# A change to a kernel

A Trainium2 kernel in raw Bass. Each change is traced through the code before it is run; then its result is given, and at the end why.

## The inputs

From the reference program:

~~~python
kernel_name = 'mk_gnn_preln_d4_gnn_r8_15e052'
~~~

The reference program's inputs, by name, type and shape:

~~~text
x: float32 [6250, 128]
src: int32 [100000]
dst: int32 [100000]
L0_gnn_W_neigh: float32 [128, 128]
L0_gnn_b_neigh: float32 [128]
L0_gnn_W_edge: float32 [128, 256]
L0_gnn_b_edge: float32 [128]
L0_gnn_W_lin: float32 [128, 256]
L0_gnn_b_lin: float32 [128]
L1_gnn_Wq: float32 [2, 128, 128]
L1_gnn_bq: float32 [2, 128]
L1_gnn_Wk: float32 [2, 128, 128]
L1_gnn_bk: float32 [2, 128]
L1_gnn_Wv: float32 [2, 128, 128]
L1_gnn_bv: float32 [2, 128]
L1_gnn_Wo: float32 [2, 128, 128]
L1_gnn_bo: float32 [2, 128]
L1_gnn_Wpos: float32 [2, 128, 128]
L1_gnn_bpos: float32 [2, 128]
L1_gnn_Wdeg: float32 [2, 1, 128]
L1_gnn_bdeg: float32 [2, 128]
L1_gnn_ln1_g: float32 [2, 128]
L1_gnn_ln1_b: float32 [2, 128]
L1_gnn_ln2_g: float32 [2, 128]
L1_gnn_ln2_b: float32 [2, 128]
L1_gnn_W1: float32 [2, 128, 512]
L1_gnn_b1: float32 [2, 512]
L1_gnn_W2: float32 [2, 512, 128]
L1_gnn_b2: float32 [2, 128]
L2_gnn_weight: float32 [128, 128]
L2_gnn_bias: float32 [128]
L3_gnn_W1: float32 [128, 128]
L3_gnn_b1: float32 [128]
L3_gnn_W2: float32 [128, 64]
L3_gnn_b2: float32 [64]
L3_gnn_Wd: float32 [64, 128]
L3_gnn_bd: float32 [128]
~~~

## The kernel

This version passes the check below. Parts that the changes do not touch are left out, as marked.

~~~python
import concourse.bass as bass
from concourse import mybir
from contextlib import ExitStack
F32 = mybir.dt.float32
F16 = mybir.dt.float16
BF16 = mybir.dt.bfloat16
U16 = mybir.dt.uint16
I32 = mybir.dt.int32
ALU = mybir.AluOpType
ACT = mybir.ActivationFunctionType
AX = mybir.AxisListType
P = 128
N, E, D = 6250, 100000, 128
HEADS, HD, FF, DZ = 8, 16, 512, 64
NT = -(-N // P)
LAST = N - (NT - 1) * P
TG = 7
# ... lines 18 to 22 left out
S4 = 4
TWIN = 64
LOWBITS = 11
PB = 16
STEPS = -(-((E - NT) // P + NT) // (2 * PB)) * 2 * PB
GROUPS = STEPS // S4
GTURNS = STEPS // PB // 4
COLS = [STEPS, EC]
PROD_COLS = [536, 504]
# ... lines 32 to 42 left out
SLOTS = 28 * STEPS // PB
# ... lines 44 to 53 left out
AW = 2 * D + 1
# ... lines 55 to 61 left out
def wait(eng, s, what, value, slot=None):
    if isinstance(value, int) and value <= 0:
        return
    eng.wait_ge(s[what] if slot is None else s[what][slot], value + s.base[what])
def gated(eng, passed):
    eng.sem_inc(passed)
class Chain:
    def __init__(self, eng, sem, per, base=0):
        self.eng, self.sem, self.per, self.base = eng, sem, per, base
    def turn(self, g):
        self.start, self.k = g * self.per + self.base, 0
    def link(self, ins):
        self.k += 1
        ins.then_inc(self.sem, 1)
        self.eng.wait_ge(self.sem, self.start + self.k)
    def end(self):
        assert self.k == self.per, (self.base, self.k, self.per)
def build(nc, a, out, debug=None):
    with ExitStack() as ctx:
# ... lines 81 to 84 left out
        tab_h = nc.dram_tensor("tab_h", (NT * P, D), F32, kind="Internal").ap()
        tab_kv = nc.dram_tensor("tab_kv", (NT * P, 2 * D), F32, kind="Internal").ap()
        tab_x = nc.dram_tensor("tab_x", (NT * P, D), F32, kind="Internal").ap()
        placed = [nc.dram_tensor(f"placed{o}", (2 * P * STEPS, 1), I32, kind="Internal").ap() for o in range(2)]
        adj_all = nc.dram_tensor("adj", ((NW + 3) * P, NT * W4), F16, kind="Internal").ap()
# ... lines 90 to 94 left out
        ACC = sb("ACC", [P, NT * AW])
        accv = {w: ACC[:, 0:NT * w].rearrange("p (t w) -> p t w", w=w) for w in (AW, L1W)}
        LISTS = sb("LISTS", [P, 6 * STEPS])
        LO, TILE, IDX = ([LISTS[:, (2 * i + o) * STEPS:(2 * i + o + 1) * STEPS] for o in range(2)] for i in range(3))
        TILE, IDX = [t.bitcast(I32) for t in TILE], [t.bitcast(I32) for t in IDX]
        EXTAB = sb("EXTAB", [P, 2 * TWIN], I32)
        EXT_TILE, EXT_GROUP = EXTAB[0:1, 0:TWIN], EXTAB[0:1, TWIN:2 * TWIN]
        SCR = sb("SCR", [P, 7296])
        ITEM = sb("ITEM", [P, 2 * W4 + 5 * (W4 + P) // 2])
        IOTA512 = sb("IOTA512", [P, W4], F16)
# ... lines 105 to 107 left out
        ZERO = sb("ZERO", [P, D])
        STAGE = sb("STAGE", [P, 4, PB], I32)
# ... lines 110 to 125 left out
        ONES16C = sb("ONES16C", [P, P], F16)[:, :]
# ... lines 127 to 131 left out
        Gn = SCR[:, 0:4 * S4 * D].rearrange("p (r s w) -> p r s w", r=4, s=S4)
        Gw = ACC[:, NT * L1W:NT * L1W + 8 * S4 * D].rearrange("p (r s w) -> p r s w", r=4, s=S4)
        OH = SCR[:, 2048:4096].rearrange("p (r s w) -> p r s w", r=4, s=S4)
        OHT = SCR[:, 4096:5120].rearrange("p (r s w) -> p r s w", r=2, s=S4)
        M = SCR[:, 5120:5120 + 2 * S4 * L1W].rearrange("p (r s w) -> p r s w", r=2, s=S4)
        PROD = SCR[:, 6656:7168].rearrange("p (s w) -> p s w", s=S4)
        EATT = SCR[:, 7168:7168 + S4 * HEADS].rearrange("p (s h) -> p s h", s=S4)
# ... lines 139 to 146 left out
        XB = ACC[:, NT * L1W:NT * L1W + TG * D].rearrange("p (t d) -> p t d", t=TG)
        XG = ACC[:, NT * L1W + TG * D:NT * L1W + 2 * TG * D].rearrange("p (t d) -> p t d", t=TG)
# ... lines 149 to 151 left out
        ROWT, SCALED, LIFTED, MIXED, NORMED, NORMT = (fourth(i) for i in range(6))
        NODES = [SCR[:, (6 + i) * W4:(7 + i) * W4] for i in range(2)]
        TILES3 = [ACC[:, i * QJ * W4 // 2:(i + 1) * QJ * W4 // 2].bitcast(F16).rearrange("p (j w) -> p j w", j=QJ) for i in range(3)]
        EXT = ACC[:, 3 * QJ * W4 // 2:3 * QJ * W4 // 2 + NW * W4]
# ... lines 156 to 158 left out
        PLACE, PLACED = PLACE.bitcast(I32), PLACED.bitcast(I32)
        LOK, DREL, KEEP = (Xf[:, i * SLOTS:(i + 1) * SLOTS] for i in range(3))
        at = 3 * SLOTS
        assert at + 3 * W4 <= NT * D
        STG = [Xf[:, at + i * W4:at + i * W4 + W4 // 2].bitcast(F16) for i in range(3)] + \
            [ITEM[:, i * W4:i * W4 + W4 // 2].bitcast(F16) for i in range(2)]
        KEPT = STG[2]
        XS = [Xf[:, at:at + TG * D].rearrange("p (t d) -> p t d", t=TG), ITEM[:, 0:TG * D].rearrange("p (t d) -> p t d", t=TG)]
        assert TG * D <= 2 * W4
# ... lines 168 to 173 stand in the diff
        LOWF, GRPF, ENDS, TILEB, LASTS, KEND, CEND = line
        at = 7 * (STEPS + 1)
        IOTAK16, KCT = SCR[:, at:at + ITEMS // 2].bitcast(F16), SCR[:, at + 710:at + 726]
        assert at + 726 <= 7296
        CLASSK, BLOCKK = (SCR[:, i * SLOTS:(i + 1) * SLOTS] for i in range(2))
        SPAREK = ACC[:, 2 * ITEMS:2 * ITEMS + SLOTS]
        at = 2 * ITEMS + SLOTS
# ... lines 181 to 186 stand in the diff
        NW2 = NT * D // 2
        part_homes = [(Qf[:, 0:NW2], Qf[:, NW2:2 * NW2], LISTS[:, 0:NW2]),
                      (Yf[:, 0:NW2], Yf[:, NW2:2 * NW2], SCR[:, 8 * W4:8 * W4 + NW2]),
                      tuple(Qf[:, i * NW2 // 2:(i + 1) * NW2 // 2] for i in range(3))]
        PARTS = [[h.bitcast(BF16) for h in homes] for homes in part_homes]
        STEPK16, GROUPK = Yf[:, 0:ITEMS // 2].bitcast(F16), Yf[:, 710:710 + ITEMS]
        at = 710 + ITEMS
        MARKS = [Yf[:, at + i * 1030:at + (i + 1) * 1030].bitcast(F16) for i in range(2)]
        at += 2 * 1030
        TURNED = [Yf[:, at + i * W4:at + (i + 1) * W4].bitcast(F16) for i in range(3)]
        assert at + 3 * W4 <= NT * D
        SCOL, JCOL = Yf[:, NT * D - 16:NT * D - 8], Yf[:, NT * D - 8:NT * D - 7]
        full = [ACC[:, i * STEPS:(i + 1) * STEPS] for i in range(15)]
        SRCI, DSTI = full[0].bitcast(I32), full[1].bitcast(I32)
        RANK, SPR, PPR, PAYA, PAYB, START128, VALS = full[2], full[3], full[4], full[5], full[6], full[7], full[8]
        RANKI, LOWI, HIGHI, CODE = (full[i].bitcast(I32) for i in range(9, 13))
        COUNTED, SUMMED = full[13], full[14]
        assert 15 * STEPS <= NT * AW
        HW = STEPS // 2 + 32
        half = [Yf[:, i * HW:(i + 1) * HW].bitcast(F16) for i in range(9)]
        EQ, BASE16, ONESC, TID, IOTAS16 = half[0:4], half[4], half[6], half[7], half[8]
        OHS = Qf[:, 0:RING * STEPS // 2].bitcast(F16).rearrange("p (r s) -> p r s", r=RING)
        OHP = Qf[:, RING * STEPS // 2:RING * STEPS // 2 + RING * P].bitcast(F16)\
# ... lines 210 to 212 left out
        APART = [SCR[:, 6720 + i * 64:6720 + (i + 1) * 64].bitcast(F16) for i in range(2)]
        half_consts = SCR[:, 5376 + STEPS:5376 + STEPS + 4 * P].bitcast(F16).rearrange("p (k s) -> p k s", s=P)
# ... lines 215 to 221 left out
        NSTI = NSTI.bitcast(I32)
        PS = ctx.enter_context(nc.psum_tensor("PS", [P, 4096], F32))
        R = [PS[:, 0:1024], PS[:, 1024:2048]]
        SUMS = PS[:, 2048:4096]
# ... lines 226 to 228 left out
        R += [SUMS[:, 0:1024], SUMS[:, 1024:2048]]
        STARTR = SUMS[:, 1536:1537]
# ... lines 231 to 235 left out
        def end_phase(eng, key):
            n = phase[key] = phase.get(key, 0) + 1
            eng.drain().then_inc(phase_done, 1)
            eng.wait_ge(phase_done, ENGINES * n)
        def end_dense(eng):
            eng.drain().then_inc(dense_done, 1)
            eng.wait_ge(dense_done, ENGINES - 1)
# ... lines 243 to 256 left out
        def over_tiles(b, n=TG):
            return b.unsqueeze(1).broadcast_to([P, n, b.shape[1]])
        def over_features(s, w=D):
            return s.unsqueeze(2).broadcast_to([P, s.shape[1], w])
        def over_heads(s):
            return s.unsqueeze(3).broadcast_to([P, s.shape[1], HEADS, HD])
# ... lines 263 to 268 left out
        sort_sems = {k: sem(v) for k, v in dict(
            equal="bucket_marked", counted="bucket_counted", startp="bucket_steps_ready", startt="starts_summed",
            based="column_bases_ready", marked="bucket_marked_again", ranked="bucket_ranked", picked="ranks_picked",
            ge="reached_ready", tiles="tiles_summed", slots="slots_ready",
# ... lines 273 to 279 left out
        sort[0].base = {k: 1 if k in ("startp", "startt", "based", "ge", "tiles", "slots", "places") else
# ... lines 281 to 284 left out
        PASSES = ["diff", "att0", "att1"]
        once = ("oh", "tr", "oht", "exp", "prod", "att", "ex", "msg", "agg")
        names = dict(oh="onehot_built", tr="onehot_transposed", oht="onehot_t_copied",
                     exp="rows_expanded", prod="products_ready", red="products_reduced", att="scores_ready",
                     ex="exp_ready", msg="messages_ready", agg="edges_summed", acc="sums_added")
        sems = {k: sem(v) for k, v in names.items()}
        sems["staged"] = [sem(f"indices_staged{u}") for u in range(4)]
        sems["gath"] = [sem(f"gathered{u}") for u in range(4)]
        def kind_of(n):
# ... lines 294 to 300 stand in the diff
        ps, base = {}, dict.fromkeys(list(sems), 0)
        for n in PASSES:
            ps[n] = Events(sems)
            ps[n].base = dict(base)
            base = {k: base[k] + v for k, v in counts_of(n).items()}
        STAGES = {
            "a": "mv sd h t tc mm hp st free", "b": "mv sd cp s t ty tc mm zt ztc z",
            "d0": "mv sd xn xt xtc pos xp pt ptc qkv kv st free att ex", "e0": "mv sd ag at atc o xn xt xtc hid gelu o2 agg_steps",
            "d1": "mv sd xn xt xtc pos xp pt ptc qkv kv st free att ex", "e1": "mv sd mv2 sd2 ag at atc o xn xt xtc hid gelu o2 agg_steps",
        }
        meaning = dict(mv="variance_ready", sd="deviation_ready", h="h_ready", t="transposed", ty="features_transposed", tc="transposed_copied", mm="product_ready", hp="table_rows",
# ... lines 312 to 314 left out
                       qkv="qkv_ready", kv="kv_rows", att="self_scores", ex="self_exp", ag="aggregate_ready",
# ... lines 316 to 319 left out
        dense, base = {}, dict.fromkeys(stage_sems, 0)
# ... lines 321 to 353 left out
        cv, base = {}, dict.fromkeys(conv_sems, 0)
# ... lines 355 to 364 left out
        def per_group(eng, body):
            n = GROUPS // 4
            for u in range(4):
                body(0, u)
            with eng.Fori(1, n - 1) as it:
                for u in range(4):
                    body(it, u)
            for u in range(4):
# ... lines 373 to 388 stand in the diff
                skip_runtime_bounds_check_because="a count of the NT buckets that start by the step, less one")
            return tiles
        TABLE = {"diff": (tab_h, D), "att0": (tab_kv, 2 * D), "att1": (tab_kv, 2 * D)}
        def tiles_of(g):
            return range(g * T4, min(NT, g * T4 + T4))
# ... lines 394 to 403 left out
        def chunk_free(eng, m):
            k, place, q = m // ((NW + 1) * NQ), m // NQ % (NW + 1), m % NQ
            if place == 1:
                eng.wait_ge(ext_summed, k * NT + (q + 1) * QJ)
            else:
                eng.wait_ge(tiles_used, (k * NW + (0 if place == 0 else place - 1)) * NQ + q + 1)
        def parts3(k, w):
            return [p.rearrange("p (t d) -> p t d", d=w) for p in PARTS[k]]
        def counts(eng, table, low, high):
            _, got = nc.values_load_multi_w_load_instructions(table, engines=(eng.engine,), min_val=low, max_val=high)
            return got
        def values(eng, table, low, high):
            _, got = nc.values_load_multi_w_load_instructions(
                table, engines=(eng.engine,), min_val=low, max_val=high,
                skip_runtime_bounds_check_because="made from counts of steps, tiles and groups")
            return got
        @block.sync
        def _(sp):
# ... lines 422 to 439 left out
            def load_x(rows, tail, first_tile, signal):
                at = first_tile * P
                sp.dma_start(rows, a["x"][at:at + rows.shape[1] * P, :].rearrange("(t p) d -> p t d", p=P)).then_inc(signal, 16)
                if tail is not None:
                    for first, last in ((0, LAST // 16 * 16), (LAST // 16 * 16, LAST)):
                        sp.dma_start(tail[first:last, :], a["x"][(NT - 1) * P + first:(NT - 1) * P + last, :])\
                            .then_inc(signal, 16)
            sp.wait_ge(ids_cleared, 1)
            for ids, dst in ((a["src"], SRCI), (a["dst"], DSTI)):
                for first, last in ((0, 112), (112, EFULL)):
                    sp.dma_start(dst[first:last, 0:EC], ids[first * EC:last * EC].rearrange("(p c) -> p c", c=EC))\
                        .then_inc(edges_in, 16)
                sp.dma_start(dst[EFULL:EFULL + 1, 0:EREST],
# ... lines 453 to 457 left out
            nil = ZERO[:, :].bitcast(F16)
            sp.dma_start(adj_all[(NW + 1) * P:(NW + 2) * P, :].rearrange("p (k w) -> p k w", w=2 * D),
                         nil.unsqueeze(1).broadcast_to([P, NT * W4 // (2 * D), 2 * D])).then_inc(places_cleared, 16)
            load_d(0)
            load_e(0)
            for o in (1, 0):
                wait(sp, sort[o], "scattered", 16 * (COLS[o] - PROD_COLS[o]))
                if o == 0:
                    wait(sp, sort[0], "slots", 1)
# ... lines 467 to 471 left out
            def store(table, src, s, ready):
                view = table.rearrange("(t p) d -> p t d", p=P)
                sp.sem_inc(s["free"])
                with sp.Fori(0, NG) as g:
                    wait(sp, s, ready, g + 1)
                    sp.dma_start(view[:, bass.ds(g * TG, TG), :], src).then_inc(s["st"], 16)
                    wait(sp, s, "st", (g + 1) * 16)
                    sp.sem_inc(s["free"])
            def stage_indices(name, o):
# ... lines 481 to 486 left out
                def load(b, u):
                    if not isinstance(b, int) or b >= 4:
                        wait(sp, s, freed, b * (PB // S4) - 3 * (PB // S4))
                    sp.dma_start(STAGE[:, u, :], IDX[o][:, bass.ds(b * PB, PB)]).then_inc(s["staged"][u], 16)
                def store_items(b):
                    places = values(sp, STORE[name][:, bass.ds(b * n, n)], 0, EXTRA + NT)
                    for k, place in enumerate(places):
                        sp.wait_ge(ad["out"], base + b * n + (k + 1))
                        sp.dma_start(adj_blocks[bass.ds(place, P * NT), :].rearrange("(p j) w -> p j w", j=NT)[:, 0:1, :],
                                     STG[k % ring].unsqueeze(1)).then_inc(stored[k % ring], 16)
# ... lines 497 to 521 left out
            def tiles(k, place, q):
# ... lines 523 to 560 left out
            for first, last in zip(cuts[:-1], cuts[1:]):
                sp.dma_start(out[(NT - 1) * P + first:(NT - 1) * P + last, :], X[first:last, NT - 1, :]).then_inc(out_done, 16)
# ... lines 563 to 565 left out
        def _(pool):
# ... lines 567 to 616 left out
            def gathers(name, o):
                s, kind = ps[name], kind_of(name)
                table, w = TABLE[name]
                freed = "msg" if kind == "att" else "agg"
                G = Gw if kind == "att" else Gn
                def block_of(it, u, first):
                    b = it * 4 + u
                    wait(pool, s, "staged", (it + 1) * 16, u)
                    gated(pool, passed)
                    for q in range(PB // S4):
                        if not (first and u == 0):
                            wait(pool, s, freed, b * (PB // S4) + (q - 3))
                            gated(pool, passed)
                        for j in range(S4):
                            nc.gpsimd.indirect_dma_start(
                                G[:, q, j, 0:w], None, table,
                                bass.IndirectOffsetOnAxis(STAGE[:, u, q * S4 + j:q * S4 + j + 1], 0))\
                                .then_inc(s["gath"][q], 16)
# ... lines 635 to 640 left out
            def split_rows():
                homes = parts3(0, D)
                steps = [0]
                def link(ins):
                    steps[0] += 1
                    ins.then_inc(split_step, 1)
                    pool.wait_ge(split_step, steps[0])
                pool.sem_inc(rows_split)
                for g in range(NG):
                    first, second, third = (p[:, g * TG:(g + 1) * TG, :] for p in homes)
# ... lines 651 to 654 left out
                    nc.gpsimd.tensor_tensor(third, XB, second, ALU.subtract).then_inc(rows_split, 1)
# ... lines 656 to 665 left out
        def _(pe):
            pe.wait_ge(const_ready, 1)
            def rank(o):
# ... lines 669 to 683 left out
                ins.then_inc(s["tiles"], 1)
# ... lines 685 to 698 left out
            def permute(o):
# ... lines 700 to 712 left out
                wait(pe, s, "slots", 1)
# ... lines 714 to 720 left out
            def transposes(dst, src, sig, w=D):
                for j in range(TG):
                    ins = nc.tensor.transpose(dst[0:w, j * P:(j + 1) * P], src(j), IDENT[:, :])
                if sig is not None:
                    ins.then_inc(sig, 1)
            def products(dst, pairs, sig):
                for j in range(TG):
                    for k, (t, w) in enumerate(pairs):
                        ins = nc.tensor.matmul(dst[:, j, :], t(j), w, start=k == 0, stop=k == len(pairs) - 1)
                if sig is not None:
# ... lines 731 to 745 left out
            for k, (dst, src) in enumerate(((R[1], LO[0]), (SUMS[:, 0:1024], LOWF), (SUMS[:, 1024:2048], GRPF))):
                for c in range(NSC):
                    ins = nc.tensor.transpose(dst[0:SCH, c * P:(c + 1) * P], src[:, c * SCH:(c + 1) * SCH], IDENT[:, :])
# ... lines 749 to 754 left out
            def over_banks(dst, n, lhs, rhs, start, stop):
                for at in range(0, n, 512):
                    top = min(n, at + 512)
                    ins = nc.tensor.matmul(dst[:, at:top], lhs, rhs(at, top), start=start, stop=stop)
# ... lines 759 to 761 left out
            over_banks(SUMS, ITEMS, ONES16C, lambda at, top: MARKS[0][:, at:top], True, True).then_inc(ad["reached"], 1)
            pe.wait_ge(ad["step"], REACH_STEPS)
            for c in range(NSC):
                pe.wait_ge(ad["marks"], c + 1)
                mark = MARKS[(c + 1) % 2]
                over_banks(SUMS, ITEMS, ONES16C[0:SCH, :], lambda at, top: mark[0:SCH, at:top], c == 0, c == NSC - 1)\
                    .then_inc(ad["marked"], 1)
            for c in range(NSC):
# ... lines 770 to 772 left out
                over_banks(SUMS, ITEMS, lists[0], lambda at, top: mark[0:SCH, at:top], c == 0, c == NSC - 1)
# ... lines 774 to 787 left out
            def edge_pass(name, o):
                s, kind = ps[name], kind_of(name)
                w = {"att": L1W, "diff": D}[kind]
                G = Gn
                restarts = PASSES.index(name)
                def transpose(it, u):
                    gi = it * 4 + u
                    wait(pe, s, "oh", gi + 1)
                    wait(pe, s, "oht", gi)
                    for j in range(S4):
                        ins = nc.tensor.transpose(R[0][:, j * P:(j + 1) * P], OH[:, u % 4, j, :], IDENT[:, :])
                    ins.then_inc(s["tr"], 1)
                def expand(it, u):
                    gi = it * 4 + u
                    tiles = step_tiles(pe, o, gi)
                    wait(pe, s, "oht", gi + 1)
                    wait(pe, s, "att", gi - 1)
                    for j in range(S4):
                        ins = nc.tensor.matmul(R[1][:, (u % 2) * 512 + j * P:(u % 2) * 512 + (j + 1) * P],
                                               OHT[:, u % 2, j, :], Qf[:, bass.ds(tiles[j] * D, D)],
                                               start=True, stop=True)
                    ins.then_inc(s["exp"], 1)
                def summed(it, u):
                    gi = it * 4 + u
                    wait(pe, s, "oh", gi + 1)
# ... lines 813 to 830 stand in the diff
                    pe.wait_ge(ad["kept"], i + 1 + restarts)
                    nc.tensor.matmul(CLASS_SUM[k % 2], OHS1[:, k % ring, :], OHD[:, k % ring, :], start=False, stop=True,
                                     skip_group_check=True).then_inc(ad["summed"], 1)
                def body(it, u):
                    gi = it * 4 + u
                    own = items_of(name, it, u)
# ... lines 837 to 845 left out
                for bank in CLASS_SUM:
                    ins = nc.tensor.matmul(bank, ONES[:, :], ZERO[:, :].unsqueeze(1).broadcast_to([P, W4 // D, D]),
# ... lines 848 to 854 left out
            edge_pass("diff", 0)
# ... lines 856 to 879 left out
            for l in range(2):
# ... lines 881 to 891 left out
                def turn(g, first=False, last=False):
# ... lines 893 to 895 left out
                    if not first:
# ... lines 897 to 907 left out
                turn(0, first=True)
# ... lines 909 to 912 left out
                edge_pass(f"att{l}", 1)
# ... lines 914 to 964 left out
                def add(g, q):
                    m = chunk(k, group_place(g), q)
                    pe.wait_ge(tiles_in[m % 3], 16 * (m // 3 + 1))
                    for j in range(QJ):
                        t = q * QJ + j
                        half = t % halves * w
                        for i, part in enumerate(rows):
                            ins = nc.tensor.matmul(banks[g % 2][half:half + w, 0:width(g)], part[:, t, :],
                                                   TILES3[m % 3][:, j, 0:width(g)], start=t < halves and i == 0,
                                                   stop=i == last and t >= NT - halves and
                                                   not (loops and t % halves < len(tiles_of(g))))
                    ins.then_inc(tiles_used, 1)
# ... lines 977 to 1057 left out
        def _(act):
# ... lines 1059 to 1065 left out
            def copied(dst, src, s, ready, done, g, k=P, how=ACT.Copy, **operands):
                wait(act, s, ready, g + 1)
                nc.scalar.activation(dst[0:k, :], src[0:k, 0:TG * D], how, **operands).then_inc(s[done], 1)
# ... lines 1069 to 1074 left out
            def lift_columns(o):
                s, n = sort[o], PROD_COLS[o] // RING
                wait(act, s, "slots", 1)
# ... lines 1078 to 1094 left out
            for dst, src in zip(TURNED, (R[1], SUMS[:, 0:1024], SUMS[:, 1024:2048])):
                nc.scalar.activation(dst[0:SCH, :], src[0:SCH, :], ACT.Copy).then_inc(ad["copied"], 1)
# ... lines 1097 to 1105 left out
            def edge_pass(name):
                s, kind = ps[name], kind_of(name)
# ... lines 1108 to 1127 left out
                def body(it, u):
                    gi = it * 4 + u
                    before = (it, u - 1) if u else (it - 1, 3)
                    wait(act, s, "att", gi + 1)
                    if kind == "att":
                        wait(act, s, "agg", gi - 1)
                        nc.scalar.activation(M[:, u % 2, :, D:D + HEADS], EATT[:, :, :], ACT.Exp)\
                            .then_inc(s["ex"], 1)
                    else:
                        nc.scalar.activation(M[:, u % 2, :, 0:D], PROD[:, :, :], ACT.Abs).then_inc(s["msg"], 1)
# ... lines 1138 to 1156 left out
                if passes < 2:
                    last = base + sum(per) * STEPS // PB
                    act.wait_ge(ad["kept"], last + passes + 1)
                    act.wait_ge(stored[2], 16 * (used + turn * (STEPS // PB)))
# ... lines 1161 to 1193 left out
            for l in range(2):
# ... lines 1195 to 1198 left out
                def self_exp(g):
                    wait(act, s, "att", g + 1)
# ... lines 1201 to 1278 left out
        def _(dve):
# ... lines 1280 to 1302 left out
            def rank(o):
                s, c, m = sort[o], COLS[o], chain[o]
                h = c // 2
                def equal(t, what):
                    V.tensor_scalar(EQ[t % 4][:, 0:c], TID[:, 0:c], float(t), None, ALU.is_equal).then_inc(s[what], 1)
# ... lines 1308 to 1345 left out
                wait(dve, s, "tiles", 1)
# ... lines 1347 to 1360 left out
                dve.sem_inc(s["slots"])
                first = PROD_COLS[o]
                m.link(V.scalar_tensor_tensor(PLACE[:, first:c], LOWI[:, first:c], float(STEPS), HIGHI[:, first:c],
                                              ALU.mult, ALU.add))
                V.tensor_tensor(PLACE[:, first:c], PLACE[:, first:c], APPENDIX[:, first:c], ALU.min).then_inc(s["places"], 1)
# ... lines 1366 to 1423 left out
            V.tensor_copy(CEND[0:1, 0:STEPS], TILE[0][0:1, :]).then_inc(ad["row"], 1)
            V.tensor_single_scalar(KEND[:, 0:STEPS].bitcast(I32), IDX[0][:, :], W4 - 1, ALU.bitwise_and)
            c.link(V.tensor_single_scalar(LASTS[:, 0:STEPS].bitcast(I32), IDX[0][:, :], W4.bit_length() - 1,
                                          ALU.logical_shift_right))
            V.tensor_copy(LOWF[:, 0:STEPS], KEND[:, 0:STEPS].bitcast(I32))
            V.tensor_scalar(ENDS[:, 0:STEPS], LO[0][:, :], 0.0, float(NW - 1), ALU.is_lt, ALU.mult)
            V.tensor_scalar(GRPF[:, 0:STEPS], LASTS[:, 0:STEPS].bitcast(I32), float(W4), None, ALU.mult)                .then_inc(ad["row"], 1)
            dve.wait_ge(ad["row"], 2)
            c.link(V.tensor_tensor(ENDS[:, 0:STEPS], ENDS[:, 0:STEPS], LASTS[:, 0:STEPS].bitcast(I32), ALU.max))
            c.link(V.memset(TILEB[:, STEPS:STEPS + 1], float(NT)))
            dve.wait_ge(ad["spread"], 1)
            c.link(copied(TILEB[:, 0:STEPS].rearrange("p (k n) -> p k n", k=2), halves(R[0], STEPS)))
            c.link(V.tensor_tensor(LASTS[:, 0:STEPS], TILEB[:, 1:STEPS + 1], TILEB[:, 0:STEPS], ALU.subtract))
            c.link(V.scalar_tensor_tensor(ENDS[:, 0:STEPS], LASTS[:, 0:STEPS], float(NW - 1), ENDS[:, 0:STEPS],
                                          ALU.mult, ALU.max))
            dve.wait_ge(ad["iotas"], 7)
            V.scalar_tensor_tensor(KEND[:, 0:STEPS], TILEB[:, 0:STEPS], float(NW - 1), ENDS[:, 0:STEPS], ALU.mult, ALU.add)
            V.memset(LOK[:, ITEMS:SLOTS], -1.0)
            c.link(V.memset(DREL[:, ITEMS:SLOTS], -1.0))
# ... lines 1443 to 1445 left out
            V.tensor_copy(IOTA512[:, :], IOTAK[:, 0:W4])
# ... lines 1447 to 1450 left out
            def mark(k):
                if k >= 2:
                    dve.wait_ge(ad["marked"], k - 1)
                dst = MARKS[(k + 1) % 2]
                V.tensor_scalar(dst[0:SCH, 0:ITEMS], IOTAK16[0:SCH, 0:ITEMS], KCT[0:SCH, k:k + 1], None, ALU.is_gt)\
# ... lines 1456 to 1458 left out
            c.link(copied(REACHED, SUMS[:, 0:ITEMS]))
# ... lines 1460 to 1462 left out
            c.link(V.scalar_tensor_tensor(GROUPK, REACHED, -float(NW - 1), IOTAK, ALU.mult, ALU.add))
            dve.wait_ge(ad["marked"], NSC)
            V.tensor_copy(STEPK16[:, 0:ITEMS], SUMS[:, 0:ITEMS])
            c.link(V.scalar_tensor_tensor(GROUPK, GROUPK, float(NW - 1), SUMS[:, 0:ITEMS], ALU.add, ALU.subtract))
# ... lines 1467 to 1477 left out
            c.link(V.scalar_tensor_tensor(BLOCKK[:, 0:ITEMS], GROUPK, float(P * NT), REACHED, ALU.mult, ALU.add))
# ... lines 1479 to 1482 left out
            c.link(V.scalar_tensor_tensor(FULL16[:, 0:ITEMS], AGE[:, 0:ITEMS], float(CHUNK - 1), KEEP[:, 0:ITEMS],
                                          ALU.is_equal, ALU.mult))
            c.link(V.tensor_tensor_scan(NTH[:, 0:ITEMS], FULL16[:, 0:ITEMS], FULL16[:, 0:ITEMS], float(EXTRA), ALU.add, ALU.max))
            V.tensor_tensor(KEEP[:, 0:ITEMS], KEEP[:, 0:ITEMS], FULL16[:, 0:ITEMS], ALU.subtract)
            V.copy_predicated(BLOCKK[:, 0:ITEMS], FULL16[:, 0:ITEMS].bitcast(U16), NTH[:, 0:ITEMS])
            c.link(V.tensor_tensor(CODED[:, 0:ITEMS], CLASSK[:, 0:ITEMS], FULL16[:, 0:ITEMS], ALU.mult))
            c.link(V.scalar_tensor_tensor(CODED[:, 0:ITEMS], NTH[:, 0:ITEMS], SLOTID, CODED[:, 0:ITEMS], ALU.is_equal, ALU.mult))
            V.tensor_reduce(CODE1, CODED[:, 0:ITEMS], AX.X, ALU.add).then_inc(ad["coded"], 1)
            c.link(V.scalar_tensor_tensor(SPAREK, BLOCKK, -1.0, SPAREK, ALU.mult, ALU.add))
# ... lines 1492 to 1497 stand in the diff
                at = {"diff": 32, "att0": 32, "att1": 64}[n]
                V.tensor_copy(STORE[n][:, 0:count], SPAREK[at:at + 1, base:base + count])
            for k in range(2, NSC):
                pick(k)
            dve.wait_ge(ad["picked"], NSC)
            c.link(copied(LOK[:, 0:ITEMS], SUMS[:, 0:ITEMS]))
            c.link(V.scalar_tensor_tensor(DREL[:, 0:ITEMS], GROUPK, -float(W4), PS[:, 0:ITEMS], ALU.mult, ALU.add))
# ... lines 1505 to 1510 left out
            def layer_norm(c, s, n, src, dst, what=None, g=None):
# ... lines 1512 to 1521 left out
                for j in range(TG):
                    ins = V.tensor_scalar(dst[:, j, :], src(j), MV[:, j, 0:1], RSTD[:, j:j + 1],
                                          ALU.subtract, ALU.mult)
# ... lines 1525 to 1528 left out
            def turn_of(t, g):
                return t[:, bass.ds(g * TG, TG), :]
            def tile_in(t, g):
                return lambda j: t[:, bass.ds(g * TG + j, 1), :].rearrange("p t d -> p (t d)")
# ... lines 1533 to 1558 left out
            def edge_pass(name, o):
                s, kind = ps[name], kind_of(name)
                w = {"att": L1W, "diff": AW}[kind]
                G = Gw if kind == "att" else Gn
                def onehot(it, u):
                    gi = it * 4 + u
                    V.tensor_tensor(OH[:, u % 4, :, :], over_tiles(IOTA[:, :], S4),
                                    over_features(LO[o][:, bass.ds(gi * S4, S4)]), ALU.is_equal)\
                        .then_inc(s["oh"], 1)
                def add(it, u, tiles, j):
                    gi = it * 4 + u
# ... lines 1570 to 1577 stand in the diff
                        V.tensor_tensor(dst, dst, SUMS[:, more:more + D + 1], ALU.add).then_inc(s["acc"], 1)
# ... lines 1579 to 1584 stand in the diff
                        dve.wait_ge(ad["summed"], i - (ring - 1))
                    V.tensor_scalar(OHS1[:, k % ring, :], IOTA512[:, 0:P], LOK[:, bass.ds(i, 1)], None, ALU.is_equal)
                    V.tensor_scalar(OHD[:, k % ring, :], IOTA512[:, :], DREL[:, bass.ds(i, 1)], None, ALU.is_equal)\
                        .then_inc(ad["built"], 1)
                def body(it, u):
                    gi = it * 4 + u
# ... lines 1591 to 1597 stand in the diff
                            add(*before, tiles, j)
                    wait(dve, s, "exp", gi + 1)
                    wait(dve, s, "gath", (it + 1) * (16 * S4), u)
                    rows = R[1][:, (u % 2) * 512:(u % 2) * 512 + 512].rearrange("p (s w) -> p s w", s=S4)
                    if kind == "diff":
                        wait(dve, s, "msg", gi)
                        V.tensor_tensor(PROD[:, :, :], rows, G[:, u, :, 0:D], ALU.subtract).then_inc(s["att"], 1)
                        sums(0)
                        if exists(gi + 3):
                            onehot(*later)
                        sums(1, 2, 3)
                        if exists(gi + 1):
                            for each in next_items(name, it, u):
                                item(*each)
                    else:
                        V.tensor_tensor(PROD[:, :, :], rows, G[:, u, :, 0:D], ALU.mult).then_inc(s["prod"], 1)
# ... lines 1614 to 1633 stand in the diff
                    item(*each)
                if kind == "att":
                    V.memset(M[:, :, :, D + HEADS:L1W], 1.0)
                if kind == "diff":
                    V.memset(M[:, :, :, D:D + 1], 1.0)
# ... lines 1639 to 1648 stand in the diff
            edge_pass("diff", 0)
            c = Chain(dve, dB["steps"], CHAIN["b"], dB.base["steps"])
            for g in range(NG):
                c.turn(g)
                copied(CT[:, 0, :], OUTD[:, bass.ds(g * TG, TG)])
                c.link(V.tensor_scalar(CT[:, 1, :], OUTD[:, bass.ds(g * TG, TG)], 1.0, None, ALU.max))
# ... lines 1655 to 1685 left out
            for l in range(2):
# ... lines 1687 to 1692 left out
                c.link(V.tensor_scalar(row["bq"], row["bq"], float(HD) ** -0.5, None, ALU.mult))
# ... lines 1694 to 1702 left out
                def placed(g):
                    place.turn(g)
                    copied(CT[:, 0, :], DEGN[:, bass.ds(g * TG, TG)])
# ... lines 1706 to 1713 left out
                def projected(g):
                    tail.turn(g)
                    wait(dve, s, "qkv", g + 1)
                    tail.link(V.scalar_tensor_tensor(turn_of(Q, g), Rt[1], float(HD) ** -0.5, over_tiles(row["bq"]),
# ... lines 1718 to 1723 left out
                    signal(V.tensor_scalar(ATT[:, :, :], ATT[:, :, :], -50.0, 50.0, ALU.max, ALU.min), s, "att", g)
                    wait(dve, s, "ex", g + 1)
                    acc = turn_of(accv[L1W], g)
                    tail.link(V.tensor_tensor(heads(acc[:, :, 0:D]), heads(KV[:, :, D:2 * D]),
                                              over_heads(EX[:, :, :]), ALU.mult))
                    tail.link(copied(acc[:, :, D:D + HEADS], EX[:, :, :]))
                    tail.link(copied(acc[:, :, D + HEADS:L1W], ZERO[:, 0:TG].unsqueeze(2)))
# ... lines 1731 to 1756 left out
                def aggregate(g):
                    mean.turn(g)
                    acc = turn_of(accv[L1W], g)
# ... lines 1760 to 1800 left out
            def extra_sums(k, w):
                for q in range(NQ):
                    gs = values(dve, EXT_GROUP[:, q * QJ:(q + 1) * QJ], 0, NW - 1)
                    for j in range(QJ):
# ... lines 1805 to 1807 left out
                        dst = EXT[0:w, bass.ds(gs[j] * W4, W4)]
                        V.tensor_tensor(dst, dst, EXTRA_SUM[k][(q * QJ + j) % 2][0:w, :], ALU.add).then_inc(ext_added, 1)
# ... lines 1810 to 1820 left out
            for g in range(NW):
# ... lines 1822 to 1850 left out
                rest = rows4(SCALED, g)
                c.link(V.tensor_tensor(rest, rows4(banks[4], g), over_features(DI[:, own.start:own.stop]), ALU.mult))
                split(c, rest, *(turn4(p, g) for p in parts3(1, D))).then_inc(s["hs"], 1)
# ... lines 1854 to 1863 left out
            for g in range(NW):
# ... lines 1865 to 1868 left out
                rest = rows4(MIXED, g, DZ)
                c.link(V.tensor_tensor(rest, rows4(banks[2], g, DZ), over_features(DI[:, own.start:own.stop], DZ), ALU.mult))
                split(c, rest, *(p[:, own.start:own.stop, :] for p in parts3(2, DZ))).then_inc(s["hs"], 1)
# ... lines 1872 to 1912 left out
~~~

## The check

Each version is built for the chip and then run in the instruction-level simulator with its race detector on. The run must end, and the outputs must be finite and agree with the reference within bounds. A version can fail by a data race, a semaphore race, a deadlock, NaN or inf, wrong values, a read of memory that it has not written, or a refusal by the build. The simulator fills memory that was never written with NaN and refuses most reads of bytes that still belong to an earlier tile.

## Change 1, to the kernel above

~~~diff
--- before.py
+++ after.py
@@ -168,6 +168,8 @@
         OHD = ITEM[:, 2 * W4:2 * W4 + 5 * W4 // 2].bitcast(F16).rearrange("p (r w) -> p r w", r=5)
         OHS1 = ITEM[:, 2 * W4 + 5 * W4 // 2:].bitcast(F16).rearrange("p (r w) -> p r w", r=5)
         STORE = {"diff": TILE[0][32:33, :], "att0": TILE[1][32:33, :], "att1": TILE[0][64:65, :]}
+        SLOTS_OF, BASES = TILE[1][96:97, :], TILE[1][64:65, 0:GROUPS]
+        NIL16 = ZERO[:, :].bitcast(F16)
         XA = Q
         IOTAK, REACHED = ACC[:, 0:ITEMS], ACC[:, ITEMS:2 * ITEMS]
         line = [SCR[:, i * (STEPS + 1):(i + 1) * (STEPS + 1)] for i in range(7)]
@@ -181,6 +183,7 @@
         AGE, NTH, CODED = (ACC[:, at + i * SLOTS:at + (i + 1) * SLOTS] for i in range(3))
         AGE = AGE.bitcast(I32)
         FULL16 = ACC[:, at + 3 * SLOTS:at + 3 * SLOTS + SLOTS // 2].bitcast(F16)
+        FIRSTS = ACC[0:1, at + 4 * SLOTS:at + 4 * SLOTS + GROUPS].bitcast(I32)
         SLOTID, CODE1 = SMALL[:, 4:5], SMALL[:, 5:6]
         Qf = Q[:, :, :].rearrange("p t d -> p (t d)")
         Yf = Y[:, :, :].rearrange("p t d -> p (t d)")
@@ -294,7 +297,8 @@
             return "att" if n.startswith("att") else "diff"
         def counts_of(n):
             c = {k: GROUPS for k in once}
-            c.update(staged=16 * STEPS // PB // 4, gath=16 * S4 * GROUPS // 4, acc=S4 * GROUPS, red=GROUPS)
+            c.update(staged=16 * STEPS // PB // 4, gath=16 * S4 * GROUPS // 4, red=GROUPS,
+                     acc=GROUPS if kind_of(n) == "att" else S4 * GROUPS)
             unused = {"att": (), "diff": ("prod", "ex", "red")}
             c.update({k: 0 for k in unused[kind_of(n)]})
             return c
@@ -373,16 +377,18 @@
                 body(n - 1, u)
         def exists(gi):
             return not isinstance(gi, int) or gi < GROUPS
-        def sums_at(kind, j):
-            if kind == "diff":
-                return (j * 512, j * 512 + D) if j < 3 else (AW, 1024 + AW)
-            return j * 256, None
+        def sums_at(j):
+            return (j * 512, j * 512 + D) if j < 3 else (AW, 1024 + AW)
         def items_of(name, it, u):
             base, per, ring = PLAN[name]
             first = sum(per[0:u])
             return [(base + it * sum(per) + k, k, ring) for k in range(first, first + per[u])]
         def next_items(name, it, u):
             return items_of(name, it if u < 3 else it + 1, (u + 1) % 4)
+        def group_slots(eng, gi):
+            return values(eng, SLOTS_OF[:, bass.ds(gi * S4, S4)], 0, S4 - 1)
+        def group_base(eng, gi):
+            return values(eng, BASES[:, bass.ds(gi, 1)], 0, NT - S4)[0]
         def step_tiles(eng, o, gi):
             _, tiles = nc.values_load_multi_w_load_instructions(
                 TILE[o][0:1, bass.ds(gi * S4, S4)], engines=(eng.engine,), min_val=0, max_val=NT - 1,
@@ -813,18 +819,25 @@
                     wait(pe, s, "msg", gi + 1)
                     if kind != "att":
                         wait(pe, s, "gath", (it + 1) * (16 * S4), u)
+                    if kind == "att":
+                        slots = group_slots(pe, gi)
+                        wait(pe, s, "acc", gi)
+                        for k in range(2):
+                            nc.tensor.matmul(SUMS[:, k * 512:(k + 1) * 512], NIL16[:, 0:P], IOTA512[:, :],
+                                             start=True, stop=True)
+                        for j in range(S4):
+                            ins = nc.tensor.matmul(SUMS[:, bass.ds(slots[j] * 256, w)], OH[:, u % 4, j, :], M[:, u % 2, j, :],
+                                                   start=False, stop=True, skip_group_check=True)
+                        ins.then_inc(s["agg"], 1)
+                        return
                     wait(pe, s, "acc", gi * S4)
                     for j in range(S4):
                         oh = OH[:, u % 4, j, :]
-                        at, more = sums_at(kind, j)
+                        at, more = sums_at(j)
                         dst = SUMS[:, at:at + w]
-                        if kind == "att":
-                            ins = nc.tensor.matmul(dst, oh, M[:, u % 2, j, :], start=True, stop=True)
-                        else:
-                            ins = nc.tensor.matmul(dst, oh, G[:, u, j, 0:w], start=True, stop=True)
-                        if kind == "diff":
-                            ins = nc.tensor.matmul(SUMS[:, more:more + D + 1], oh, M[:, u % 2, j, 0:D + 1],
-                                                   start=True, stop=True)
+                        nc.tensor.matmul(dst, oh, G[:, u, j, 0:w], start=True, stop=True)
+                        ins = nc.tensor.matmul(SUMS[:, more:more + D + 1], oh, M[:, u % 2, j, 0:D + 1],
+                                               start=True, stop=True)
                     ins.then_inc(s["agg"], 1)
                 def item(i, k, ring):
                     pe.wait_ge(ad["built"], i + 1)
@@ -1492,6 +1505,10 @@
             c.link(V.tensor_scalar(SPAREK, SPAREK, 1.0, None, ALU.add))
             c.link(V.tensor_tensor(SPAREK, SPAREK, KEEP, ALU.mult))
             c.link(V.scalar_tensor_tensor(SPAREK, BLOCKK, -1.0, SPAREK, ALU.add, ALU.add))
+            first, rest = TILE[1][0:1, :].rearrange("p (g s) -> p g s", s=S4), SLOTS_OF.rearrange("p (g s) -> p g s", s=S4)
+            c.link(V.tensor_single_scalar(FIRSTS, first[:, :, 0], float(NT - S4), ALU.min))
+            V.tensor_copy(BASES, FIRSTS)
+            V.tensor_tensor(rest, first, FIRSTS.unsqueeze(2).broadcast_to([1, GROUPS, S4]), ALU.subtract)
             for n in PASSES:
                 base, per, _ = PLAN[n]
                 count = sum(per) * STEPS // PB
@@ -1570,8 +1587,8 @@
                     if j == 0:
                         wait(dve, s, "agg", gi + 1)
                     wait(dve, s, "acc", gi * S4 + j)
-                    at, more = sums_at(kind, j)
-                    if more is not None and more != at + D:
+                    at, more = sums_at(j)
+                    if more != at + D:
                         dst = ACC[:, bass.ds(tiles[j] * w, D)]
                         V.tensor_tensor(dst, dst, SUMS[:, at:at + D], ALU.add)
                         dst = ACC[:, bass.ds(tiles[j] * w + D, D + 1)]
@@ -1579,6 +1596,14 @@
                         return
                     dst = ACC[:, bass.ds(tiles[j] * w, w)]
                     V.tensor_tensor(dst, dst, SUMS[:, at:at + w], ALU.add).then_inc(s["acc"], 1)
+                def add_group(it, u):
+                    gi = it * 4 + u
+                    base = group_base(dve, gi)
+                    wait(dve, s, "agg", gi + 1)
+                    dst = ACC[:, bass.ds(base * w, S4 * w)].rearrange("p (s w) -> p s w", s=S4)
+                    sums = SUMS[:, 0:S4 * 256].rearrange("p (s w) -> p s w", s=S4)[:, :, 0:w]
+                    wait(dve, s, "acc", gi)
+                    V.tensor_tensor(dst, dst, sums, ALU.add).then_inc(s["acc"], 1)
                 def item(i, k, ring):
                     first = PLAN[name][0] + ring
                     if not isinstance(i, int) or i >= first:
@@ -1591,7 +1616,7 @@
                     later = (it if u < 1 else it + 1, (u + 3) % 4)
                     before = (it, u - 1) if u else (it - 1, 3)
                     tiles = None
-                    if not (isinstance(gi, int) and gi == 0):
+                    if kind == "diff" and not (isinstance(gi, int) and gi == 0):
                         tiles = step_tiles(dve, o, before[0] * 4 + before[1])
                     def sums(*js):
                         for j in js if tiles else ():
@@ -1614,20 +1639,19 @@
                         wait(dve, s, "prod", gi + 1)
                         wait(dve, s, "ex", gi)
                         V.tensor_reduce(EATT[:, :, :], heads(PROD[:, :, :]), AX.X, ALU.add).then_inc(s["red"], 1)
-                        sums(0)
+                        if not (isinstance(gi, int) and gi == 0):
+                            add_group(*before)
                         wait(dve, s, "red", gi + 1)
                         V.tensor_scalar(EATT[:, :, :], EATT[:, :, :], -50.0, 50.0, ALU.max, ALU.min)\
                             .then_inc(s["att"], 1)
                         if exists(gi + 3):
                             onehot(*later)
-                        sums(1)
                         ahead = next_items(name, it, u) if exists(gi + 1) else []
                         for each in ahead[0:1]:
                             item(*each)
                         wait(dve, s, "ex", gi + 1)
                         V.tensor_tensor(heads(M[:, u % 2, :, 0:D]), heads(G[:, u, :, D:2 * D]),
                                         over_heads(M[:, u % 2, :, D:D + HEADS]), ALU.mult).then_inc(s["msg"], 1)
-                        sums(2, 3)
                         for each in ahead[1:]:
                             item(*each)
                 for each in items_of(name, 0, 0):
@@ -1639,10 +1663,12 @@
                 for u in range(3):
                     onehot(0, u)
                 per_group(dve, body)
-                tiles = step_tiles(dve, o, GROUPS - 1)
-                for j in range(S4):
-                    add(GROUPS // 4 - 1, 3, tiles, j)
+                if kind == "att":
+                    add_group(GROUPS // 4 - 1, 3)
                 if kind == "diff":
+                    tiles = step_tiles(dve, o, GROUPS - 1)
+                    for j in range(S4):
+                        add(GROUPS // 4 - 1, 3, tiles, j)
                     wait(dve, s, "acc", S4 * GROUPS)
                     V.tensor_copy(OUTD, accv[AW][:, :, 2 * D])
                 end_phase(dve, "dve")
~~~

### Trace

**Step 1. The hunks in order.**
- Names: `SLOTS_OF` is row 96 of `TILE[1]`, `BASES` is row 64, columns 0:GROUPS, and `NIL16` is an fp16 view of `ZERO`.
- `FIRSTS`: row 0 of ACC at `at + 4 * SLOTS`, int32.
- `counts_of`: `acc` becomes GROUPS for att and stays S4*GROUPS for diff.
- `sums_at` loses `kind`. `group_slots` and `group_base` are register loads.
- PE `summed`, att: two zeroing matmuls over SUMS 0:1024, then four accumulating matmuls at run-time offsets, one `agg`.
- DVE list phase: one linked min, one copy, one subtract.
- DVE `add` is now diff only. `add_group` does one [P, 4, w] add per group.
- DVE body and tail: `sums(0)`, `sums(1)` and `sums(2, 3)` leave the att branch, and `add_group(*before)` takes the place of `sums(0)`. The tail is split by kind.

**Step 2. Sizes.** (99951 // 128) + 49 = 780 + 49 = 829, rounded up to a multiple of 32: STEPS = 832, GROUPS = 208, four-turn count 52, SLOTS = 1456. ITEMS is an omitted constant; the spacing of 710 for `ITEMS // 2` points to 1420. `at` = 2840 + 1456 = 4296, so `FULL16` occupies 8664:9392 and `FIRSTS` 10120:10328. ACC has 49*257 = 12593 columns. The new view is inside it.

**Step 3. Does FIRSTS hit live data?** Columns 10120:10328 lie in `full[12]` (9984:10816), which is `CODE` of the sort. The list phase already reads `LO[0]` and `IDX[0]`, the sort's results, and overwrites SRCI and DSTI with IOTAK. The sort's payload has therefore been consumed. Later, `Gw` spans 6713:10809 and is filled by gathers in the att passes. The clearing of ACC before diff is in omitted lines. It has to follow the SPAREK reads made by the STORE copies, which stand after the new lines on the same engine. An earlier clearing of only the tail cannot be excluded from print.

**Step 4. Do rows 64 and 96 of TILE[1] belong to anyone?** STORE uses `TILE[0][32]`, `TILE[1][32]` and `TILE[0][64]`, so neither new row coincides. `part_homes[0]` uses LISTS 0:3136, which covers TILE[1] columns 2496:3136 on all rows. It would destroy `TILE[1][0:1]` as well, and `expand` reads that through att1. Its write by `split_rows` must therefore come after the att passes, and the new rows share that lifetime.

**Step 5. The three list instructions.** `first[:, :, 0]` is [1, 208], and so is `FIRSTS`. The min is linked, so the copy and the subtract read finished data; that matters because the Trainium skill says in its VectorE page that a DVE read right after a DVE write needs a semaphore. The two inputs of the subtract both start on partition 0, so the two-SBUF-input quadrant hazard does not arise. Outputs start at 64 and 96, quadrant starts, one lane each. Integers up to 48 are exact in fp32. The copy and subtract are not linked, but their readers run after `edge_pass("diff", 0)`, whose `end_phase` drains each engine and gathers all of them.

**Step 6. The extra link.** It raises the step semaphore by one. `pe.wait_ge(ad["step"], REACH_STEPS)` belongs to a point before the `marks`, earlier in the chain, so its number is unchanged. Whether this chain calls `end()` with a fixed `per` stands in omitted lines. That remains a risk.

**Step 7. Are four slots enough?** The tile of a step is "a count of the NT buckets that start by the step, less one", so it never falls. About 2040 edges per bucket makes about 16 steps, so a group of four crosses at most one boundary.
- First tile 0: base 0, slots 0 or 1.
- First tile 44, later 45: base 44, slots 0 and 1.
- First tile 47, later 48: base 45, slots 2 and 3.
- First tile 48: base 45, all slots 3.

The bound 0..S4-1 holds. With base 45 and w = 137 the slice is 6165:6713, exactly NT*L1W, so `Gw` at 6713 is not touched.

**Step 8. PSUM accumulation.** SUMS 0:1024 is banks 4 and 5. The zeroing matmul has lhsT [128, 128] fp16 and rhs [128, 512] fp16, one bank each. IOTA512 holds 0..511, finite, written in the list phase, so the products are 0. With start it clears the bits, then sets them on all 512 columns. The PSUM page of the Trainium skill says a later matmul without the first flag adds where the bit is set. Two steps on slot 0 therefore sum, and an unused slot reads as zero, never stale. Offsets 0, 256, 512 and 768 plus 137 stay inside one bank each. Does the wider zeroing harm CLASS_SUM? The replaced att code already used start=True in both banks, and diff used banks 4, 5 and 6 with start=True while CLASS_SUM accumulated, so its sums have to live elsewhere.

**Step 9. Semaphores, group by group.**
- gi = 0: PE skips `acc` 0, zeroes, accumulates, agg = 1.
- gi = 1: DVE computes PROD and the reduce, then `add_group(0, 0)` waits agg 1 and gives acc 1. PE's `summed` for 1 needs acc 1 and msg 2; DVE posts msg 2 after the add.
- gi = 100: `add_group` for 99 waits agg 100 and acc 99; PE group 100 waits acc 100.
- End: `add_group(51, 3)` waits agg 208 and acc 207, giving 208, the count in `counts_of`.

PE increments `agg` on its last matmul, and matmuls complete in order. The zeroing of group gi waits for acc gi, the completion of the add that read those banks. There is no cycle: the add stands where `sums(0)` stood, with the same agg wait.

**Step 10. Waits lost with the removed sums.** `onehot` for gi+3 overwrites OH slot (u+3)%4, last read by `summed` of gi-1. It needs agg gi. `sums(0)` supplied that, and `add_group(*before)` supplies it now, ahead of `onehot`. At gi = 0 slot 3 is fresh. For ACC read-modify-write between groups, `wait(dve, s, "acc", gi)` orders each add after the previous one.

**Step 11. Operands.** The group add has one PSUM input over two banks and an SBUF input and output, all [P, 4, 137]. `M[..., 0:137]` is fully written: 128 by msg, 8 by exp, 1 by the memset. PE now loads four more registers per group; the register budget is not printed.

**Step 12. Weighing.** No printed line gives a fault. The riskiest new access is the run-time-offset accumulation into SUMS, closed by the zeroing matmuls behind `wait(pe, s, "acc", gi)`. The remaining doubts are the chain's unseen count, the unseen clearing of ACC and PE registers, with a build refusal the likeliest alternative. The forecast is a pass.

Verdict before the run: it passes the check (chance of passing: 80 in 100).

### Result

The version passed the check. It also gave the right result on a Trainium2 chip.

## Why change 1 passed

A near version failed with a data race:

~~~text
RaceCondition: Single-core race (core 0)
WRITE(SCR) without proper synchronization with prior op READ(SCR) which is PE instruction #9550, but this WRITE is only synchronized with PE instructions through #9546.
Prior Instruction I-10556 :  PE Matmult out=[dt.float32@PS_set:R[PE_tmp_10554][[4096, 128], [1, 137]]] in=[dt.float32@SCR_set+5120:[[7296, 128], [1, 137]], dt.float32@SCR_set+2048:[[7296, 128], [1, 128]]] start_tensor_calc=False stop_tensor_calc=True tile_size=(128, 128) tile_position=(0, 0) 
[cut]
~~~

From that version to this one:

~~~diff
--- before.py
+++ after.py
@@ -1640,4 +1640,6 @@
                         wait(dve, s, "ex", gi)
                         V.tensor_reduce(EATT[:, :, :], heads(PROD[:, :, :]), AX.X, ALU.add).then_inc(s["red"], 1)
+                        if not (isinstance(gi, int) and gi == 0):
+                            add_group(*before)
                         wait(dve, s, "red", gi + 1)
                         V.tensor_scalar(EATT[:, :, :], EATT[:, :, :], -50.0, 50.0, ALU.max, ALU.min)\
@@ -1645,6 +1647,4 @@
                         if exists(gi + 3):
                             onehot(*later)
-                        if not (isinstance(gi, int) and gi == 0):
-                            add_group(*before)
                         ahead = next_items(name, it, u) if exists(gi + 1) else []
                         for each in ahead[0:1]:
~~~

The easiest break is the reuse of `OH`. Its ring has four slots, and in turn gi DVE runs `onehot(*later)` into slot (u+3)%4, the slot that PE's `summed` read for group gi-1. The write is safe only once `agg` has reached gi. The removed `sums(0)` carried that wait. Now `add_group(*before)` does, through `wait(dve, s, "agg", gi + 1)` with its own gi one lower, and it stands ahead of `onehot(*later)`.

The near version differs only in placing `add_group(*before)` after `onehot(*later)`. Its message names a PE matmult of width 137 reading `SCR_set+2048`, which is OH slot 0 at j = 0, and `SCR_set+5120`, which is M slot 0. The unordered operation is a WRITE to SCR, synchronized with PE only through #9546, not #9550. The message does not name the writer; it is likely the `onehot` in a u = 1 turn.

The rule comes from the message and the code: a ring slot that another engine reads may be rewritten only after a wait that covers its last reader.

The new sums hold because the two zeroing matmuls clear and then set the bits of banks 4 and 5, behind `wait(pe, s, "acc", gi)`. The PSUM page says that later matmuls without the first flag then add. The near version on a chip: not run.

The trace in hindsight. The forecast was right. Step 10 decided it: it found the wait lost with `sums(0)` and the call that replaces it. Step 4 has a wrong index, "TILE[1] columns 2496:3136": those are LISTS columns, and in TILE[1] they are 0:640. Its conclusion stands, since BASES occupies columns 0:208.

Step 7's four-slot bound rested on a guess of about 2040 edges per bucket; the result supports it for the tested inputs only. Steps 3, 6 and 11 left open the clearing of ACC, the chain's count and PE registers. The check's pass shows that none of them fails there.

To carry over. When one merged add replaces several per-step adds, list every wait the removed calls carried, and check that the replacement makes each wait before the next write to the ring slot it protected.
